# A change to a kernel

A Trainium2 kernel in raw Bass. Each change is traced through the code before it is run; then its result is given, and at the end why.

## The inputs

The reference program's inputs, by name, type and shape:

~~~text
L0_attn_x: float32 [16, 256, 128]
L0_attn_Wq: float32 [128, 128]
L0_attn_bq: float32 [128]
L0_attn_Wl: float32 [128, 32]
L0_attn_bl: float32 [32]
L0_attn_Wk: float32 [32, 128]
L0_attn_bk: float32 [128]
L0_attn_Wv: float32 [32, 128]
L0_attn_bv: float32 [128]
L0_attn_Wo: float32 [128, 128]
L0_attn_bo: float32 [128]
L0_ffn_w1_w: float32 [512, 128]
L0_ffn_w1_s: float32 [512]
L0_ffn_w2_w: float32 [512, 128]
L0_ffn_w2_s: float32 [512]
L0_ffn_h1_w: float32 [512, 512]
L0_ffn_h1_s: float32 [512]
L0_ffn_h2_w: float32 [512, 512]
L0_ffn_h2_s: float32 [512]
L0_ffn_w3_w: float32 [128, 512]
L0_ffn_w3_s: float32 [128]
L0_c: float32 [16, 128]
L0_wmod: float32 [128, 768]
L1_attn_Wq: float32 [128, 128]
L1_attn_Wk: float32 [128, 128]
L1_attn_Wv: float32 [128, 128]
L1_attn_Wo: float32 [128, 128]
L1_attn_bo: float32 [128]
L1_attn_betas: float32 [1, 4, 1, 1]
L1_attn_mem: float32 [4, 32, 32]
L1_attn_z: float32 [4, 32, 1]
L1_ffn_Wg: float32 [8, 128]
L1_ffn_bg: float32 [8]
L1_ffn_w1: float32 [8, 256, 128]
L1_ffn_w2: float32 [8, 128, 128]
L1_c: float32 [16, 128]
L1_wmod: float32 [128, 768]
~~~

## The kernel

This version passes the check below. Parts that the changes do not touch are left out, as marked.

~~~python
from contextlib import ExitStack
import concourse.bass as bass
from concourse import mybir
F32 = mybir.dt.float32
F32R = mybir.dt.float32r
BF16 = mybir.dt.bfloat16
ALU = mybir.AluOpType
ACT = mybir.ActivationFunctionType
AX = mybir.AxisListType
P = 128
B = 16
S = 256
D = 128
NT = S // P
# ... lines 15 to 21 left out
HROWS = P // 2
TERMS = [(0, 0), (0, 1), (1, 0), (1, 1), (0, 2), (2, 0)]
NB = 4
MAXROW = len(TERMS) * DH0
HALF = P // 2
SROWS = MAXROW + 3
PES = {"ln": 0, "max_turn": 2, "qk": 3, "O0": 5, "v": 8, "O1": 9, "back": 11, "out": 12, "turn_y": 14,
       "pv_s": (11, 15), "pv_t": (3, 7)}
DVE = {"negmax": 0, "stats": 2, "O0": 6, "O1": 10, "add": 15}
ACTS = {"hT": 0, "maxT": 1, "qk": 3, "v": 7, "OTn": 11, "y": 12, "OT_s": (11, 15), "OT_t": (3, 6)}
F = 512
FB = F // P
FFN_PLAN = [("w1", FB, 1, 0), ("w2", FB, 1, FB), ("h1", FB, FB, 2 * FB), ("h2", FB, FB, 2 * FB + FB * FB),
            ("w3", 1, FB, 2 * FB + 2 * FB * FB)]
FFN_BLOCKS = 2 * FB + 2 * FB * FB + FB
H1 = 4
# ... lines 38 to 47 stand in the diff
X_LOADED = 16 * X_LOADS
class Names:
    pass
def batch_valid(b):
    return not isinstance(b, int) or 0 <= b < B
def at_least(eng, sem, value):
    if isinstance(value, int) and value <= 0:
        return
    eng.wait_ge(sem, value)
# ... lines 57 to 59 left out
def tensors(nc, ctx, tag):
    def sb(name, shape, dt=F32):
        return ctx.enter_context(nc.sbuf_tensor(f"{tag}_{name}", shape, dt))
    def ps(name, shape, dt=F32):
        return ctx.enter_context(nc.psum_tensor(f"{tag}_{name}", shape, dt))
# ... lines 65 to 70 left out
    def sem(name):
        mine.append(nc.alloc_semaphore(f"{tag}_s_{name}"))
        return mine[-1]
    return sb, ps, sem
def prepare(nc, k, a):
    with ExitStack() as ctx:
        sb, ps, sem = tensors(nc, ctx, "prep")
# ... lines 78 to 93 left out
        p_c = ps("p_c", [P, 512])
# ... lines 95 to 116 left out
        block = ctx.enter_context(nc.Block())
        @block.sync
        def _(sp):
# ... lines 120 to 125 left out
            for to, of in loads:
                sp.dma_start(to, of).then_inc(small_loaded, 16)
            for half in range(2):
                rows = slice(half * HROWS, (half + 1) * HROWS)
# ... lines 130 to 133 left out
            for n, name in ((2, "L0_attn_bv"), (3, "L0_attn_bo")):
                sp.dma_start(cols[:, n:n + 1], a[name].rearrange("(d o) -> d o", o=1)).then_inc(small_loaded, 16)
            for n, name in enumerate(("L0_wmod", "L1_wmod")):
                sp.dma_start(wmod[:, n, :], a[name]).then_inc(wmod_loaded, 16)
            per = B * NT // X_LOADS
            for n in range(X_LOADS):
                part = slice(n * per, (n + 1) * per)
                sp.dma_start(k.X[:, part, :], x_view[:, part, :]).then_inc(k.x_loaded, 16)
            sp.wait_ge(k.x_loaded, X_LOADED)
        SMALL = 16 * 14
        @block.gpsimd
        def _(pool):
            pool.memset(k.ident[:], 0.0).then_inc(zeroed, 1)
            pool.wait_ge(zeroed, 1)
            pool.affine_select(out=k.ident[:], in_=k.ident[:], compare_op=ALU.not_equal, fill=1.0, base=0,
                               pattern=[[-1, P]], channel_multiplier=1).then_inc(ident_ready, 1)
            pool.wait_ge(ident_ready, 1)
            pool.tensor_copy(k.ident16[:], k.ident[:]).then_inc(ident_ready, 1)
            pool.memset(k.minus_half[:], -0.5)
            pool.memset(k.memz[:], 0.0)
            for r in range(NB):
                pool.memset(k.V[r][:, :, :, DH0 + 1:], 0.0)
                if r >= 2:
                    pool.memset(k.QK[r][:, :, 1, :], 1.0)
        @block.tensor
        def _(pe):
            pe.wait_ge(ident_ready, 1)
            pe.wait_ge(small_loaded, SMALL)
            for n in range(2):
                mm = pe.transpose(p_c[:, n * B:(n + 1) * B], c_nat[:, n, :], k.ident[0:B, 0:B])
            mm.then_inc(c_turned, 1)
            pe.transpose(p_w[0:LAT, 0:P], wl[:], k.ident[:]).then_inc(wl_turned, 1)
            pe.wait_ge(wlT_ready, 1)
            pe.wait_ge(perm_ready, 2)
            pe.matmul(p_v[:, 0:D], wlT[:], wk_perm[:], start=True, stop=True)
            pe.matmul(p_v[:, D:2 * D], wlT[:], wv[:], start=True, stop=True).then_inc(w_made, 1)
            pe.matmul(p_b[:, 0:1], wk_perm[:], lat_bias[:], start=True, stop=True)
            pe.matmul(p_b[:, 1:2], wv[:], lat_bias[:], start=True, stop=True).then_inc(bias_made, 1)
            pe.wait_ge(c_silu, 1)
            pe.wait_ge(wmod_loaded, 32)
            for n in range(2):
                for j in range(6):
                    at = (n * 6 + j) * B
                    mm = pe.matmul(p_mod[:, at:at + B], wmod[:, n, j * D:(j + 1) * D],
                                   silu_c[:, n * B:(n + 1) * B], start=True, stop=True)
            mm.then_inc(mod_made, 1)
            pe.wait_ge(bv_ready, 1)
            pe.matmul(p_c[:, 0:1], k.wo0[:], bv_col[:], start=True, stop=True).then_inc(bo_made, 1)
        @block.scalar
        def _(act):
            act.wait_ge(c_turned, 1)
            act.activation(tanh_c[:], p_c[:, 0:2 * B], ACT.Tanh, scale=0.5).then_inc(c_tanh, 1)
        @block.vector
        def _(dve):
# ... lines 188 to 199 left out
            dve.tensor_scalar(half_c[:], p_c[:, 0:2 * B], 0.5, None, ALU.mult).then_inc(c_half, 1)
            dve.wait_ge(c_half, 1)
            dve.scalar_tensor_tensor(out=silu_c[:], in0=tanh_c[:], scalar=1.0, in1=half_c[:],
                                     op0=ALU.add, op1=ALU.mult).then_inc(c_silu, 1)
# ... lines 204 to 209 left out
            dve.tensor_tensor(bv_col[:], p_b[:, 1:2], cols[:, 2:3], ALU.add).then_inc(bv_ready, 1)
            dve.wait_ge(bo_made, 1)
            dve.tensor_tensor(k.bo0[:], p_c[:, 0:1], cols[:, 3:4], ALU.add).then_inc(gate_step, 1)
            dve.wait_ge(mod_made, 1)
            dve.tensor_copy(k.mod[:], p_mod[:, 0:2 * 6 * B].rearrange("p (n j b) -> p n j b", n=2, j=6)).then_inc(gate_step, 1)
# ... lines 215 to 224 left out
            dve.scalar_tensor_tensor(out=g, in0=gate_sign[:], scalar=-1.0, in1=gate_abs[:],
                                     op0=ALU.add, op1=ALU.mult).then_inc(gate_step, 1)
            dve.wait_ge(gate_step, 5)
            dve.tensor_scalar(k.gbo0[:], k.mod[:, 0, GA, :], k.bo0[:, 0:1], None, ALU.mult)
def late_loads(k, a):
# ... lines 230 to 241 left out
    for h in range(H1):
        rows = slice(h * DH1, (h + 1) * DH1)
# ... lines 244 to 250 left out
def attention0(nc, k, a):
    with ExitStack() as ctx:
        sb, ps, sem = tensors(nc, ctx, "att0")
# ... lines 254 to 261 left out
        rest = sb("rest", [P, 2, S])
        parts = [sb(f"parts{n}", [P, 2, 3, S], BF16) for n in range(2)]
# ... lines 264 to 335 left out
        def pe_tiles(pe, max_of, scores_of):
# ... lines 337 to 347 left out
            for i in range(NT):
                if max_of is not None:
                    rows = head_rows(w, MAXROW)
# ... lines 351 to 354 left out
                if scores_of is not None:
                    rows = head_rows(sw, SROWS)
# ... lines 357 to 470 left out
        def dve_normalise_O(dve, b, u):
# ... lines 472 to 479 left out
            for i in range(NT):
                ins = dve.tensor_tensor(O[:, i, 8 * u:8 * u + 8, :].rearrange("p (g h) d -> p g h d", g=2),
# ... lines 482 to 525 left out
        def act_exp(act, b, t):
# ... lines 527 to 578 left out
        def sp_stack(sp, b, r):
            at_least(sp, scoredT, PAIRS * (b - NB + 1))
            at_least(sp, stacked, 16 * STACK_DMAS * b)
            for part, ready in enumerate((part0_ready, part1_ready, part2_ready)):
                sp.wait_ge(ready, b + 1)
                for n, of in enumerate(TERMS):
                    if max(of) != part:
                        continue
                    for w in range(2):
                        rows = slice(w * HALF + n * DH0, w * HALF + (n + 1) * DH0)
# ... lines 589 to 620 left out
        block = ctx.enter_context(nc.Block())
        @block.sync
        def _(sp):
            for n in range(WHOLE.start):
                sp_step(sp, n, n % NB)
            for turn in range(0, LOOPS):
                for r in range(NB):
                    sp_step(sp, turn * NB + (WHOLE.start + r), r)
            late = late_loads(k, a)
            assert len(late) == LATE_LOADS
            per_step = -(-len(late) // (LAST - WHOLE.stop))
            for n in range(WHOLE.stop, LAST):
                sp_step(sp, n, n % NB)
                for to, of in late[:per_step]:
                    sp.dma_start(to, of, allow_slow_non_contiguous=True).then_inc(k.late_loaded, 16)
                late = late[per_step:]
        @block.gpsimd
        def _(pool):
            pool_normalise(pool, 0)
            for n in range(WHOLE.start):
                pool_step(pool, n, n % NB)
            for turn in range(0, LOOPS):
                for r in range(NB):
                    pool_step(pool, turn * NB + (WHOLE.start + r), r)
            for n in range(WHOLE.stop, B):
                pool_step(pool, n, n % NB)
        @block.tensor
        def _(pe):
            for n in range(WHOLE.start):
                pe_step(pe, n, n % NB)
            for turn in range(0, LOOPS):
                for r in range(NB):
                    pe_step(pe, turn * NB + (WHOLE.start + r), r)
            for n in range(WHOLE.stop, LAST):
                pe_step(pe, n, n % NB)
        @block.scalar
        def _(act):
            for n in range(WHOLE.start):
                act_step(act, n, n % NB)
            for turn in range(0, LOOPS):
                for r in range(NB):
                    act_step(act, turn * NB + (WHOLE.start + r), r)
            for n in range(WHOLE.stop, LAST):
                act_step(act, n, n % NB)
        @block.vector
        def _(dve):
            dve_stats(dve, 0)
            for n in range(WHOLE.start):
                dve_step(dve, n, n % NB)
            for turn in range(0, LOOPS):
                for r in range(NB):
                    dve_step(dve, turn * NB + (WHOLE.start + r), r)
            for n in range(WHOLE.stop, LAST):
                dve_step(dve, n, n % NB)
def ffn_weights(nc, k, sb):
# ... lines 676 to 679 left out
    with ExitStack() as ctx:
        sbt, ps, sem = tensors(nc, ctx, "ffn0w")
# ... lines 682 to 685 left out
        ones = sbt("ones", [P, 1])
# ... lines 687 to 692 left out
        raw = k.raw_ffn
        scales = k.ffn_scales
        p_t = [ps(f"p_t{n}", [P, 4, P]) for n in range(4)]
# ... lines 696 to 708 left out
        block = ctx.enter_context(nc.Block())
        @block.tensor
        def _(pe):
            for g, (n, of, name, i) in enumerate(groups):
                pe.wait_ge(k.late_loaded, LATE_LOADED)
                at_least(pe, lo_ready, g - 3)
                for j, o in enumerate(of):
                    mm = pe.transpose(p_t[g % 4][:, j, :], raw[:, o, :], k.ident[:])
                mm.then_inc(turned, 1)
            pe.wait_ge(ones_ready, 1)
            pe.wait_ge(inexact_step, 2)
            pe.matmul(p_count[0:1, 0:1], inexact[:], ones[:], start=True, stop=True).then_inc(counted, 1)
        @block.gpsimd
        def _(pool):
            pool.memset(ones[:], 1.0).then_inc(ones_ready, 1)
        @block.scalar
        def _(act):
            def sum_lo(g):
                n, of, name, i = groups[g]
                act.wait_ge(lo_ready, g + 1)
                at_least(act, lo_summed, g // 2)
                act.activation(lo_abs[:], dest(name, i, "lo").bitcast(F32), ACT.Abs, accum_out=lo_sums[:, g:g + 1]
                               ).then_inc(lo_summed, 1)
            for g, (n, of, name, i) in enumerate(groups):
                act.wait_ge(turned, g + 1)
                act.activation(dest(name, i, "hi"), p_t[g % 4][:].rearrange("p j d -> p (j d)"), ACT.Copy
                               ).then_inc(hi_ready, 1)
                if g % 2 == 0 and g >= 2:
                    sum_lo(g - 1)
        @block.vector
        def _(dve):
            for g, (n, of, name, i) in enumerate(groups):
                dve.wait_ge(hi_ready, g + 1)
                dve.tensor_tensor(dest(name, i, "lo"), p_t[g % 4][:].rearrange("p j d -> p (j d)"),
                                  dest(name, i, "hi").bitcast(F32), ALU.subtract).then_inc(lo_ready, 1)
                if g % 2 == 0:
                    dve.wait_ge(lo_ready, g + 1)
                    dve.tensor_reduce(lo_sums[:, g:g + 1], dest(name, i, "lo").bitcast(F32), AX.X, ALU.add,
                                      apply_absolute_value=True).then_inc(lo_summed_dve, 1)
            dve.wait_ge(lo_summed_dve, (len(groups) + 1) // 2)
            dve.wait_ge(lo_summed, len(groups) // 2)
            dve.tensor_reduce(lo_sum[:], lo_sums[:], AX.X, ALU.add).then_inc(inexact_step, 1)
            dve.wait_ge(inexact_step, 1)
            dve.tensor_scalar(inexact[:], lo_sum[:], 0.0, None, ALU.not_equal).then_inc(inexact_step, 1)
            dve.wait_ge(counted, 1)
            dve.tensor_copy(k.rows_inexact[:], p_count[0:1, 0:1])
            dve.wait_ge(k.late_loaded, LATE_LOADED)
            dve.scalar_tensor_tensor(out=k.ab_scale[:], in0=scales[:, 0, :], scalar=0.5, in1=scales[:, 1, :],
                                     op0=ALU.mult, op1=ALU.mult)
            dve.tensor_scalar(k.half_s1[:], scales[:, 0, :], 0.5, None, ALU.mult)
            dve.tensor_scalar(k.w3_gate[:], k.mod[:, 0, GB, :], k.w3_scale[:, 0:1], None, ALU.mult)
# ... lines 760 to 762 left out
    mm = pe.matmul(out, w_hi, x_lo, start=False, stop=last and w_lo_is_zero)
# ... lines 764 to 766 left out
def layer_norm_steps(nc, k, sb, sem, tag=""):
# ... lines 768 to 778 left out
    def dve_stats(dve, b):
        if not isinstance(b, int) or b >= 1:
            wait_apart(dve, k, n.xn_ready, b)
        for i in range(NT):
            dve.bn_stats(n.stats[:, i, :], k.X[:, bass.ds(b * NT + i, 1), :]).then_inc(n.stats_step, 1)
# ... lines 784 to 789 left out
        dve.tensor_scalar(n.var_eps[:], n.meanvar[:, :, 1], EPS, None, ALU.add).then_inc(n.var_ready, 1)
# ... lines 791 to 808 left out
def ffn0(nc, k):
    with ExitStack() as ctx:
        sb, ps, sem = tensors(nc, ctx, "ffn0s")
# ... lines 812 to 883 left out
        def pe_step(pe, n, r, exact):
# ... lines 885 to 910 left out
            for group in groups_of(n):
                pe.wait_ge(u_ready, HB * B)
# ... lines 913 to 928 left out
        def act_u_hi(act, b, r, q):
            act.wait_ge(u_ready, HB * b + q + 1)
            at_least(act, h1_made, HB * (b - 1))
            act.activation(u_hi[r][:, 2 * q:2 * q + 2, :], u[q][:], ACT.Copy).then_inc(u_hi_ready, 1)
# ... lines 933 to 974 left out
        def dve_u(dve, b, r, q):
            dve.wait_ge(tanh_ready, HB * b + q + 1)
            at_least(dve, u_ready, HB * (b - 1) + q + 1)
            dve.scalar_tensor_tensor(out=gated[q][:], in0=tanh_a[q][:], scalar=1.0, in1=p_a[q][:],
                                     op0=ALU.add, op1=ALU.mult).then_inc(gated_ready, 1)
# ... lines 980 to 982 left out
            for m in range(2):
                ins = dve.scalar_tensor_tensor(out=u[q][:, m, :], in0=p_b[q][:, m, :],
# ... lines 985 to 987 left out
        def dve_lo(dve, b, r, q, ready, read, read_at, lo, hi, g_buf, lo_ready):
            dve.wait_ge(ready, HB * b + q + 1)
            at_least(dve, read, read_at)
            dve.tensor_tensor(lo[r][:, 2 * q:2 * q + 2, :], g_buf[q][:], hi[r][:, 2 * q:2 * q + 2, :].bitcast(F32),
                              ALU.subtract).then_inc(lo_ready, 1)
        def dve_step(dve, n, r):
# ... lines 994 to 1009 left out
            if batch_valid(n):
# ... lines 1011 to 1013 left out
                dve.tensor_tensor(h_lo[r][:], hT[:], h_hi[r][:].bitcast(F32), ALU.subtract).then_inc(h_lo_ready, 1)
# ... lines 1015 to 1022 left out
        block = ctx.enter_context(nc.Block())
        @block.gpsimd
        def _(pool):
            ln.pool_rstd(pool, 0)
            for b in range(1, B):
                ln.pool_rstd(pool, b)
# ... lines 1029 to 1037 left out
        def _(pe):
            rows_inexact = pe.value_load(k.rows_inexact[0:1, 0:1], min_val=0, max_val=P)
            with pe.If(rows_inexact == 0):
                pe_program(pe, exact=True)
            with pe.Else():
                pe_program(pe, exact=False)
        @block.scalar
        def _(act):
            for n in range(WHOLE0):
                act_step(act, n, n % 2)
            for turn in range(0, LOOPS):
                for r in range(2):
                    act_step(act, turn * 2 + (WHOLE0 + r), (WHOLE0 + r) % 2)
            for n in range(WHOLE0 + 2 * LOOPS, LAST):
                act_step(act, n, n % 2)
        @block.vector
        def _(dve):
            ln.dve_stats(dve, 0)
            ln.dve_normalise(dve, 0)
            for n in range(WHOLE0):
                dve_step(dve, n, n % 2)
            for turn in range(0, LOOPS):
                for r in range(2):
                    dve_step(dve, turn * 2 + (WHOLE0 + r), (WHOLE0 + r) % 2)
            for n in range(WHOLE0 + 2 * LOOPS, LAST):
                dve_step(dve, n, n % 2)
# ... lines 1064 to 1070 stand in the diff
    k.gbo1 = wsb("gbo1", [P, B])
    k.mask16 = wsb("mask16", [P, P], BF16)
    with ExitStack() as ctx:
        sb, ps, sem = tensors(nc, ctx, "att1w")
# ... lines 1075 to 1086 stand in the diff
        mask_ready = sem("mask_ready")
        block = ctx.enter_context(nc.Block())
        @block.gpsimd
        def _(pool):
            pool.memset(k.mask16[:], 0.0).then_inc(mask_ready, 1)
            pool.wait_ge(mask_ready, 1)
            pool.affine_select(out=k.mask16[:], in_=k.mask16[:], compare_op=ALU.is_ge, fill=MASKED, base=0,
                               pattern=[[-1, P]], channel_multiplier=1).then_inc(mask_ready, 1)
        @block.tensor
        def _(pe):
            pe.wait_ge(k.late_loaded, LATE_LOADED)
            for n in range(4):
                mm = pe.transpose(p_t[:, n, :], raw[:, n, :], k.ident[:])
            mm.then_inc(turned, 1)
            pe.transpose(p_g[:, 0:E], k.raw_g[:], k.ident[0:E, 0:E]).then_inc(wg_turned, 1)
        @block.scalar
        def _(act):
            act.wait_ge(k.late_loaded, LATE_LOADED)
            act.activation(tanh_b[:], beta[:], ACT.Tanh, scale=0.5).then_inc(tanh_ready, 1)
        @block.vector
        def _(dve):
            dve.wait_ge(tanh_ready, 1)
            dve.tensor_scalar(k.gate_m[:], tanh_b[:, 0:1], 0.5, 0.5, ALU.mult, ALU.add)
            dve.tensor_scalar(gate_a[:], tanh_b[:, 1:], -0.5, 0.5, ALU.mult, ALU.add).then_inc(gate_ready, 1)
            dve.wait_ge(k.late_loaded, LATE_LOADED)
            dve.wait_ge(gate_ready, 1)
            dve.tensor_scalar(k.memz[:, 0:D], k.memz[:, 0:D], k.gate_m[:, 0:1], None, ALU.mult)
            dve.tensor_scalar(k.gbo1[:], k.mod[:, 1, GA, :], bo[:, 0:1], None, ALU.mult)
            dve.wait_ge(turned, 1)
            for n, name in enumerate(("wq1", "wk1", "wv1", "wo1")):
                if name == "wv1":
                    dve.tensor_tensor(k.w[name][:].rearrange("p (h d) -> p h d", h=H1),
                                      p_t[:, n, :].rearrange("p (h d) -> p h d", h=H1),
# ... lines 1120 to 1131 stand in the diff
    with ExitStack() as ctx:
        sb, ps, sem = tensors(nc, ctx, "att1")
# ... lines 1134 to 1136 left out
        gating = gating_steps(k, sem, 0, EARLY * NT)
# ... lines 1138 to 1163 left out
        p_t = [ps(f"p_t{n}", [P, 512]) for n in range(2)]
# ... lines 1165 to 1188 left out
        probT_ready = sem("probT_ready")
# ... lines 1190 to 1200 left out
        beats_cleared = sem("beats_cleared")
        h_hi_ready = sem("h_hi_ready")
# ... lines 1203 to 1208 stand in the diff
            pe.wait_ge(k_lo_ready, m + 1)
            pe.wait_ge(q_lo_ready, m + 1)
            at_least(pe, exped, 2 * m - 1 + i)
            rows = slice(i * P, (i + 1) * P)
            for h in range(H1):
                out = bank[:, h, :]
                pe.matmul(out, q_hi[o][:, h, rows], k_hi[o][:, 0:keys], start=True, stop=False, skip_group_check=True)
                pe.matmul(out, q_hi[o][:, h, rows], k_lo[o][:, 0:keys], start=False, stop=False, skip_group_check=True)
                pe.matmul(out, q_lo[o][:, h, rows], k_hi[o][:, 0:keys], start=False, stop=False, skip_group_check=True)
                mm = pe.matmul(bank[:, h, keys - P:keys], k.ident16[:], k.mask16[:], start=False, stop=True,
                               skip_group_check=True)
            mm.then_inc(scored, 1)
        def pe_step(pe, n, r):
            f, m, t, y, w = n, n - 1, n - 3, n - 4, n - 6
# ... lines 1223 to 1228 stand in the diff
                        at_least(pe, logits_ready, w)
                    for h in range(2):
                        pe.transpose(p_t[g][:, h * S:h * S + P], prob0[o][:, 2 * g + h, :], k.ident[:])
                        mm = pe.transpose(p_t[g][:, h * S + P:(h + 1) * S], prob1[o][:, 2 * g + h, 0:P], k.ident[:])
# ... lines 1233 to 1256 left out
            if batch_valid(t):
                pe.wait_ge(probT_ready, 3 * t + 1)
# ... lines 1259 to 1263 left out
            if batch_valid(t):
# ... lines 1265 to 1269 left out
                pe.wait_ge(probT_ready, 3 * t + 3)
                pe.wait_ge(v_ready, t + 1)
                for j, (keys, q0) in enumerate(((probT0, 0), (probT1, P))):
                    for h in range(H1):
                        rows = slice(h * DH1, (h + 1) * DH1)
# ... lines 1275 to 1287 left out
            if batch_valid(y):
# ... lines 1289 to 1296 left out
                for i in range(NT):
                    mm = pe.transpose(p_m[:, i * P:(i + 1) * P], yT[:, i * P:(i + 1) * P], k.ident[:])
                mm.then_inc(y_turned, 1)
            if batch_valid(w):
                pe.wait_ge(hT2_ready, w + 1)
                pe.wait_ge(probT_ready, 3 * of_batches(t + 1) - (1 if batch_valid(t) else 0))
                at_least(pe, logits_ready, w)
                for i in range(NT):
# ... lines 1305 to 1310 stand in the diff
                at_least(pe, x_added, y + 1)
                for i in range(NT):
                    mm = pe.matmul(p_m[:, i * D:(i + 1) * D], hT[o][:, i * P:(i + 1) * P], k.w["wv1"][:],
                                   start=True, stop=True)
                mm.then_inc(v_made, 1)
        def act_exp(act, m, o, i, bank, prob):
# ... lines 1317 to 1323 left out
        def act_step(act, n, r):
            f, m, t, y, w = n, n - 1, n - 3, n - 4, n - 6
            o = (r + 1) % 2
            if batch_valid(t):
                for g in range(2):
                    act.wait_ge(probs_turned, 3 * t + g + 1)
                    at_least(act, pv_made, t)
                    act.activation(probT0[:, 2 * g:2 * g + 2, :], p_t[g][:].rearrange("p (h q) -> p h q", h=2), ACT.Copy
                                   ).then_inc(probT_ready, 1)
            if batch_valid(y):
                act.wait_ge(y_made, y + 1)
                at_least(act, y_turned, y)
                act.activation(yT[:], p_n[:, 0:S], ACT.Identity, bias=k.gbo1[:, bass.ds(y, 1)],
                               scale=k.mod[:, 1, GA, bass.ds(y, 1)]).then_inc(yT_ready, 1)
            if batch_valid(f):
                act.wait_ge(ln.xn_turned, f + 1)
                at_least(act, v_made, m)
                act.activation(hT[r][:], p_m[:, 0:S], ACT.Identity, bias=k.mod[:, 1, SA, bass.ds(f, 1)],
                               scale=k.mod[:, 1, CA, bass.ds(f, 1)]).then_inc(hT_ready, 1)
# ... lines 1343 to 1345 left out
                act.activation(qT[:], p_n[:, 0:S], ACT.Copy).then_inc(qT_ready, 1)
                at_least(act, k_lo_ready, f)
                act.activation(kT[:], p_n[:, S:2 * S], ACT.Copy).then_inc(kT_ready, 1)
            if isinstance(n, int) and n == EARLY + 7:
                gating.act_exp(act)
            if batch_valid(t):
                act.wait_ge(probs_turned, 3 * t + 3)
                act.activation(probT1[:], p_t[0][:].rearrange("p (h q) -> p h q", h=H1), ACT.Copy).then_inc(probT_ready, 1)
# ... lines 1354 to 1363 left out
            if batch_valid(f):
                act.wait_ge(kT_ready, f + 1)
                at_least(act, scored, 2 * m)
                act.activation(k_hi[r][:], kT[:], ACT.Copy).then_inc(k_hi_ready, 1)
                act.wait_ge(q_min_ready, f + 1)
                at_least(act, sq_ready, f)
                act.activation(q_exp[:], q_min[:], ACT.Exp).then_inc(q_exp_ready, 1)
            if batch_valid(t):
# ... lines 1372 to 1377 stand in the diff
                at_least(act, pv_made, n - 2)
                act.activation(V[o][:], p_m[:, 0:NT * D].rearrange("p (i d) -> p i d", i=NT), ACT.Copy
                               ).then_inc(v_ready, 1)
        def dve_max(dve, m, i, bank):
            dve.wait_ge(scored, 2 * m + i + 1)
            at_least(dve, exped, 2 * m)
            dve.tensor_reduce(rowmax[:, i, :], bank[:], AX.X, ALU.max).then_inc(maxed, 1)
            dve.wait_ge(maxed, 2 * m + i + 1)
            dve.tensor_scalar(negmax[:, i, :], rowmax[:, i, :], -1.0, None, ALU.mult).then_inc(negmax_ready, 1)
        def dve_step(dve, n, r):
# ... lines 1388 to 1400 left out
            if batch_valid(f):
# ... lines 1402 to 1405 left out
                for h in range(H1):
                    rows = slice(h * DH1, (h + 1) * DH1)
# ... lines 1408 to 1413 left out
            if batch_valid(f):
                dve.wait_ge(k_hi_ready, f + 1)
                dve.tensor_tensor(k_lo[r][:], kT[:], k_hi[r][:].bitcast(F32), ALU.subtract).then_inc(k_lo_ready, 1)
# ... lines 1417 to 1424 left out
            if batch_valid(m):
                dve.wait_ge(a_made, m + 1)
                dve.tensor_scalar(den[:], read[:, :, D:D + H1], 1e-6, None, ALU.add).then_inc(den_ready, 1)
            if batch_valid(y):
                dve.wait_ge(y_turned, y + 1)
                x = k.X[:, bass.ds(y * NT, NT), :]
                dve.tensor_tensor(x, x, p_m[:, 0:S].rearrange("p (i d) -> p i d", i=NT), ALU.add).then_inc(x_added, 1)
# ... lines 1432 to 1434 left out
            if batch_valid(w):
                dve.wait_ge(logits_made, w + 1)
                dve.tensor_tensor(k.logits[:, bass.ds(w * NT, NT), :],
                                  p_t[1][:, 0:NT * E].rearrange("p (i e) -> p i e", i=NT),
                                  k.bg[:].unsqueeze(1).to_broadcast([P, NT, E]), ALU.add).then_inc(logits_ready, 1)
            if batch_valid(m):
                dve.wait_ge(rden_ready, m + 1)
                at_least(dve, pv_made, n - 2)
                for i in range(NT):
                    ins = dve.tensor_tensor(A[o][:, i], read[:, i, 0:D].rearrange("p (h d) -> p h d", h=H1),
                                            rden[:, i, :].unsqueeze(2).to_broadcast([P, H1, DH1]), ALU.mult)
                ins.then_inc(A_ready, 1)
            if batch_valid(f):
                dve.wait_ge(q_hi_ready, f + 1)
                for h in range(H1):
                    rows = slice(h * DH1, (h + 1) * DH1)
                    ins = dve.tensor_tensor(q_lo[r][rows, h, :], qT[rows, :], q_hi[r][rows, h, :].bitcast(F32),
# ... lines 1452 to 1455 left out
            if batch_valid(f):
                dve.wait_ge(q_exp_ready, f + 1)
                at_least(dve, a_made, m)
                dve.scalar_tensor_tensor(out=sq[r][:], in0=qT[:], scalar=0.0, in1=q_exp[:], op0=ALU.max, op1=ALU.add
                                         ).then_inc(sq_ready, 1)
            if isinstance(n, int) and n == EARLY + 6:
                dve.wait_ge(logits_ready, EARLY)
                dve.wait_ge(beats_cleared, 1)
# ... lines 1464 to 1471 stand in the diff
                ln.pool_rstd(pool, n + 1)
            if batch_valid(z):
# ... lines 1474 to 1482 left out
        block = ctx.enter_context(nc.Block())
        def walk(eng, step, last=LAST):
            for n in range(WHOLE0):
                step(eng, n, n % 2)
            for turn in range(0, LOOPS):
                for r in range(2):
# ... lines 1489 to 1494 stand in the diff
                pool.memset(q_hi[n][:].bitcast(F32), 0.0)
                ins = pool.memset(q_lo[n][:].bitcast(F32), 0.0)
# ... lines 1497 to 1503 stand in the diff
            pe.wait_ge(cleared, 1)
            walk(pe, pe_step)
        @block.scalar
        def _(act):
            walk(act, act_step)
        @block.vector
        def _(dve):
            dve.wait_ge(cleared, 1)
# ... lines 1512 to 1520 stand in the diff
    hi_ready = sem("moe_hi_ready")
    lo_ready = sem("moe_lo_ready")
# ... lines 1523 to 1535 left out
    def act_group(act, g):
        act.wait_ge(turned, g + 1)
        act.activation(dest(g, "hi"), bank(g), ACT.Copy).then_inc(hi_ready, 1)
    def dve_group(dve, g):
        dve.wait_ge(hi_ready, g + 1)
# ... lines 1541 to 1546 stand in the diff
    k.weight = wsb("weight", [P, TILES_ALL, E])
    k.beats = wsb("beats", [P, TILES_ALL, E, E])
# ... lines 1549 to 1563 stand in the diff
    logits, top, shifted, weight, rank = (x[:, tiles] for x in (k.logits, k.top, k.shifted, k.weight, k.rank))
    def then(dve, ins):
        g.count += 1
        ins.then_inc(g.chain, 1)
        dve.wait_ge(g.chain, g.count)
    def dve_rank(dve):
# ... lines 1570 to 1572 left out
        for e in range(E):
            for lo, hi, op in ((0, e, ALU.is_ge), (e + 1, E, ALU.is_gt)):
                if hi > lo:
                    ins = dve.tensor_tensor(k.beats[:, tiles, e, lo:hi], logits[:, :, lo:hi],
# ... lines 1577 to 1579 left out
    def act_exp(act):
        act.wait_ge(g.shifted_ready, 1)
        act.activation(weight, shifted, ACT.Exp).then_inc(g.weight_ready, 1)
    def dve_weigh(dve):
        total, rtotal = k.total[:, tiles], k.rtotal[:, tiles]
        dve.wait_ge(g.weight_ready, 1)
        then(dve, dve.scalar_tensor_tensor(out=weight, in0=rank, scalar=TOP - 0.5, in1=weight,
# ... lines 1587 to 1631 stand in the diff
        LAG = 3
        RING = 4
        act_g = [sb(f"act_g{n}", [P, U]) for n in range(2)]
        act_u = [sb(f"act_u{n}", [P, U]) for n in range(2)]
        z = [sb(f"z{n}", [P, U]) for n in range(RING)]
        z_hi = [sb(f"z_hi{n}", [P, U], F32R) for n in range(RING)]
        z_lo = [sb(f"z_lo{n}", [P, U], F32R) for n in range(RING)]
# ... lines 1639 to 1648 stand in the diff
        prod_ready = sem("prod_ready")
        z_ready = sem("z_ready")
# ... lines 1651 to 1668 left out
        def pe_turn(pe, u):
            pe.wait_ge(yT_ready, u + 1)
            at_least(pe, x_added, u)
            for j in range(UT):
                mm = pe.transpose(p_m[:, j * P:(j + 1) * P], yT[:, j * P:(j + 1) * P], k.ident[:])
            mm.then_inc(y_turned, 1)
# ... lines 1675 to 1684 stand in the diff
                if e >= LAG:
                    pe_down(pe, u, e - LAG)
# ... lines 1687 to 1690 left out
        def act_hi(act, u, e):
            i = u * E + e
            act.wait_ge(z_ready, i + 1)
            at_least(act, down_made, i - RING + 1)
            act.activation(z_hi[e % RING][:], z[e % RING][:], ACT.Copy).then_inc(z_hi_ready, 1)
# ... lines 1696 to 1714 left out
        def dve_add(dve, u):
            dve.wait_ge(y_turned, u + 1)
            x = k.X[:, bass.ds(u * UT, UT), :]
            dve.tensor_tensor(x, x, p_m[:].rearrange("p (t d) -> p t d", t=UT), ALU.add).then_inc(x_added, 1)
        def dve_unit(dve, u, first=False):
            for e in range(E):
                i = u * E + e
                dve.wait_ge(silu_ready, i + 1)
# ... lines 1723 to 1731 stand in the diff
            for e in range(E):
                i = u * E + e
                pool.wait_ge(z_hi_ready, i + 1)
                at_least(pool, down_made, i - RING + 1)
                pool.tensor_tensor(z_lo[e % RING][:], z[e % RING][:], z_hi[e % RING][:].bitcast(F32), ALU.subtract
                                   ).then_inc(z_lo_ready, 1)
        x_out = out.rearrange("b (i p) d -> p (b i) d", p=P)
        block = ctx.enter_context(nc.Block())
        @block.gpsimd
        def _(pool):
            pool_unit(pool, 0)
            for u in range(1, UNITS):
                pool_unit(pool, u)
        @block.tensor
        def _(pe):
            pe_unit(pe, 0, first=True)
            for u in range(1, UNITS):
                pe_unit(pe, u)
            for e in range(E - LAG, E):
                pe_down(pe, UNITS - 1, e)
            pe_turn(pe, UNITS - 1)
        @block.scalar
        def _(act):
            act_unit(act, 0, first=True)
            for u in range(1, UNITS):
                act_unit(act, u)
            act_hi(act, UNITS - 1, E - 1)
            act_y(act, UNITS - 1)
        @block.vector
        def _(dve):
            dve_unit(dve, 0, first=True)
            for u in range(1, UNITS):
                dve_unit(dve, u)
            dve_add(dve, UNITS - 1)
# ... lines 1766 to 1771 stand in the diff
            sp.wait_ge(stored, 16 * UNITS)
def build(nc, a, out):
    k = Names()
    k.w = {}
    with ExitStack() as ctx:
        sb, ps, sem = tensors(nc, ctx, "top")
        k.X = sb("X", [P, B * NT, D])
        k.ident = sb("ident", [P, P])
        k.ident16 = sb("ident16", [P, P], BF16)
        k.minus_half = sb("minus_half", [P, 8])
        k.mod = sb("mod", [P, 2, 6, B])
        k.wq0, k.wk0, k.wv0, k.wo0 = (sb(f"w{x}0", [P, D]) for x in "qkvo")
        k.bq0, k.bk0, k.bo0 = (sb(f"b{x}0", [P, 1]) for x in "qko")
        k.gbo0 = sb("gbo0", [P, B])
        k.ffn_scales = sb("ffn_scales", [P, 4, FB])
        k.ab_scale = sb("ab_scale", [P, FB])
# ... lines 1788 to 1796 stand in the diff
        k.beta = sb("beta", [P, 1 + H1])
# ... lines 1798 to 1803 stand in the diff
            k.QK = [wsb(f"QK{n}", [P, PAIRS, 2, S], BF16) for n in range(NB)]
            k.V = [wsb(f"V{n}", [P, NT, H0, 32]) for n in range(NB)]
            prepare(nc, k, a)
            attention0(nc, k, a)
        wsb, _, _ = tensors(nc, ctx, "w")
        attention1_weights(nc, k, wsb)
# ... lines 1810 to 1844 left out
~~~

## The check

Each version is built for the chip and then run in the instruction-level simulator with its race detector on. The run must end, and the outputs must be finite and agree with the reference within bounds. A version can fail by a data race, a semaphore race, a deadlock, NaN or inf, wrong values, a read of memory that it has not written, or a refusal by the build. The simulator fills memory that was never written with NaN and refuses most reads of bytes that still belong to an earlier tile.

## Change 1, to the kernel above

~~~diff
--- before.py
+++ after.py
@@ -38,10 +38,14 @@
 DH1 = D // H1
 E = 8
 TOP = 2
-CP = 3
+CT_TILES = 16
+CT_GROUPS = B * NT // CT_TILES
 TILES_ALL = B * NT
-EARLY = 12
+EARLY = 8
 MOE_GU_GROUPS = 2 * E // 4
+U = 2 * S
+UNITS = B * S // U
+UT = U // P
 LATE_LOADS = 32
 LATE_LOADED = 16 * LATE_LOADS
 X_LOADS = 4
@@ -1064,7 +1068,6 @@
 MASKED = -1e30
 def attention1_weights(nc, k, wsb):
     k.wg = wsb("wg", [P, E])
-    k.sel16 = wsb("sel16", [P, E, P], BF16)
     for name in ("wq1", "wk1", "wv1", "wo1"):
         k.w[name] = wsb(name, [P, D])
     k.gate_m = wsb("gate_m", [P, 1])
@@ -1075,12 +1078,9 @@
         raw, beta, bo = k.raw_att1, k.beta, k.bo1
         tanh_b = sb("tanh_b", [P, 1 + H1])
         gate_a = sb("gate_a", [P, H1])
-        sel = sb("sel", [P, E])
-        ones = sb("ones", [P, P])
         p_t = ps("p_t", [P, 4, D])
         p_g = ps("p_g", [P, 512])
         wg_turned = sem("wg_turned")
-        sel_step = sem("sel_step")
         turned = sem("turned")
         tanh_ready = sem("tanh_ready")
         gate_ready = sem("gate_ready")
@@ -1120,12 +1120,6 @@
                                       gate_a[:].unsqueeze(2).to_broadcast([P, H1, DH1]), ALU.mult)
                 else:
                     dve.tensor_copy(k.w[name][:], p_t[:, n, :])
-            dve.memset(ones[:], 1.0).then_inc(sel_step, 1)
-            dve.tensor_reduce(sel[:], k.ident[:, 0:CP * E].rearrange("p (c e) -> p e c", e=E), AX.X, ALU.add
-                              ).then_inc(sel_step, 1)
-            dve.wait_ge(sel_step, 2)
-            for e in range(E):
-                dve.tensor_scalar(k.sel16[:, e, :], ones[:], sel[:, e:e + 1], None, ALU.mult)
             dve.wait_ge(wg_turned, 1)
             dve.tensor_copy(k.wg[:], p_g[:, 0:E])
 def attention1(nc, k):
@@ -1203,6 +1197,8 @@
         h_lo_ready = sem("h_lo_ready")
         logits_made = sem("logits_made")
         logits_ready = sem("logits_ready")
+        comb_turned = sem("comb_turned")
+        comb_ready = sem("comb_ready")
         def of_batches(x):
             return min(x, B) if isinstance(x, int) else x
         def pe_scores(pe, m, o, i, bank, keys):
@@ -1223,6 +1219,8 @@
             o = (r + 1) % 2
             if batch_valid(t):
                 pe.wait_ge(probs_ready, t + 1)
+                if n == EARLY + 9:
+                    pe.wait_ge(comb_ready, 1)
                 for g in range(2):
                     at_least(pe, probT_ready, 3 * t - g)
                     if g == 1:
@@ -1305,6 +1303,11 @@
                     mm = pe.matmul(p_t[1][:, i * E:(i + 1) * E], hT2[:, i * P:(i + 1) * P], k.wg[:],
                                    start=True, stop=True)
                 mm.then_inc(logits_made, 1)
+            if n == EARLY + 8:
+                pe.wait_ge(gating.combined, 1)
+                pe.wait_ge(probT_ready, 3 * (t + 1))
+                pe.transpose(p_t[0][:, 0:P], k.weight[:, 0:CT_TILES].rearrange("p t e -> p (t e)"), k.ident[:]
+                             ).then_inc(comb_turned, 1)
             if batch_valid(m):
                 if batch_valid(f):
                     pe.wait_ge(hT_ready, f + 1)
@@ -1372,6 +1375,9 @@
                 act.wait_ge(pv_made, t + 1)
                 at_least(act, y_made, t)
                 act.activation(OT[:], p_o[:, 0:S], ACT.Copy).then_inc(OT_ready, 1)
+            if n == EARLY + 8:
+                act.wait_ge(comb_turned, 1)
+                act.activation(k.cT[:, 0, :], p_t[0][:, 0:P], ACT.Copy).then_inc(comb_ready, 1)
             if batch_valid(m):
                 act_exp(act, m, o, 1, p_s1, prob1)
                 act.wait_ge(v_made, m + 1)
@@ -1464,8 +1470,6 @@
                 gating.dve_rank(dve)
             if isinstance(n, int) and n == EARLY + 7:
                 gating.dve_weigh(dve)
-            if isinstance(n, int) and n == EARLY + 8:
-                gating.dve_split(dve)
         def pool_step(pool, n, r):
             s, z = n - 2, n - 5
             if batch_valid(n + 1):
@@ -1489,6 +1493,13 @@
                     step(eng, turn * 2 + (WHOLE0 + r), (WHOLE0 + r) % 2)
             for n in range(WHOLE0 + 2 * LOOPS, last):
                 step(eng, n, n % 2)
+        @block.sync
+        def _(sp):
+            sp.wait_ge(comb_ready, 1)
+            store_combine(sp, k, 0)
+            sp.wait_ge(k.c_stored, 16)
+            for u in range(2):
+                load_combine(sp, k, u)
         @block.gpsimd
         def _(pool):
             for n in range(2):
@@ -1497,7 +1508,6 @@
             ins.then_inc(cleared, 1)
             ln.pool_rstd(pool, 0)
             pool.memset(k.beats[:], 0.0).then_inc(beats_cleared, 1)
-            pool.memset(k.comb16[:], 0.0)
             walk(pool, pool_step, B + 5)
         @block.tensor
         def _(pe):
@@ -1512,9 +1522,6 @@
             ln.dve_stats(dve, 0)
             ln.dve_normalise(dve, 0)
             walk(dve, dve_step)
-U = 2 * S
-UNITS = B * S // U
-UT = U // P
 def moe_weight_steps(k, sem, banks):
     w = Names()
     turned = sem("moe_turned")
@@ -1541,6 +1548,13 @@
         dve.tensor_tensor(dest(g, "lo"), bank(g), dest(g, "hi").bitcast(F32), ALU.subtract).then_inc(lo_ready, 1)
     w.pe_group, w.act_group, w.dve_group = pe_group, act_group, dve_group
     return w
+def store_combine(sp, k, g):
+    rows = k.c_dram.rearrange("t e q -> (t e) q")
+    sp.dma_start(rows[g * P:(g + 1) * P, :], k.cT[:, g, :]).then_inc(k.c_stored, 16)
+def load_combine(sp, k, u):
+    for j in range(UT):
+        of_tile = k.c_dram[u * UT + j:u * UT + j + 1].to_broadcast([P, E, P])
+        sp.dma_start(k.cb[u % 2][:, :, j * P:(j + 1) * P], of_tile).then_inc(k.c_loaded[u % 2], 16)
 def gating_tensors(k, wsb):
     k.top = wsb("top", [P, TILES_ALL])
     k.shifted = wsb("shifted", [P, TILES_ALL, E])
@@ -1549,15 +1563,15 @@
     k.rank = wsb("rank", [P, TILES_ALL, E])
     k.total = wsb("total", [P, TILES_ALL])
     k.rtotal = wsb("rtotal", [P, TILES_ALL])
-    k.wrest = wsb("wrest", [P, TILES_ALL, E])
-    k.wparts = wsb("wparts", [P, TILES_ALL, CP, E], BF16)
-    k.comb16 = wsb("comb16", [P, TILES_ALL, P], BF16)
+    k.cT = wsb("cT", [P, CT_GROUPS, P])
+    k.cb = [k.raw[:, n * E * UT:(n + 1) * E * UT, :].rearrange("p b d -> p (b d)").rearrange("p (e q) -> p e q", e=E)
+            for n in range(2)]
 def gating_steps(k, sem, t0, t1):
     g = Names()
     g.chain = sem("gating_chain")
     g.shifted_ready = sem("gating_shifted_ready")
     g.weight_ready = sem("gating_weight_ready")
-    g.parts_ready = sem("gating_parts_ready")
+    g.combined = sem("gating_combined")
     g.count = 0
     tiles = slice(t0, t1)
     shape = [P, t1 - t0, E]
@@ -1587,45 +1601,35 @@
                                            op0=ALU.is_lt, op1=ALU.mult))
         then(dve, dve.tensor_reduce(total, weight, AX.X, ALU.add))
         then(dve, dve.reciprocal(rtotal, total))
-        then(dve, dve.tensor_tensor(weight, weight, rtotal.unsqueeze(2).to_broadcast(shape), ALU.mult))
-    def dve_split(dve):
-        rest, parts = k.wrest[:, tiles], k.wparts[:, tiles]
-        then(dve, dve.tensor_copy(parts[:, :, 0, :], weight))
-        then(dve, dve.tensor_tensor(rest, weight, parts[:, :, 0, :], ALU.subtract))
-        then(dve, dve.tensor_copy(parts[:, :, 1, :], rest))
-        dve.tensor_tensor(parts[:, :, 2, :], rest, parts[:, :, 1, :], ALU.subtract).then_inc(g.parts_ready, 1)
-    g.dve_rank, g.act_exp, g.dve_weigh, g.dve_split = dve_rank, act_exp, dve_weigh, dve_split
+        dve.tensor_tensor(weight, weight, rtotal.unsqueeze(2).to_broadcast(shape), ALU.mult).then_inc(g.combined, 1)
+    g.dve_rank, g.act_exp, g.dve_weigh = dve_rank, act_exp, dve_weigh
     return g
 def router(nc, k, wsb):
     with ExitStack() as ctx:
         sb, ps, sem = tensors(nc, ctx, "router")
         g = gating_steps(k, sem, EARLY * NT, TILES_ALL)
-        p_c = [ps(f"p_c{n}", [P, 4, P], BF16) for n in range(2)]
+        p_c = ps("p_c", [P, P])
         comb_turned = sem("comb_turned")
         comb_ready = sem("comb_ready")
         block = ctx.enter_context(nc.Block())
+        @block.sync
+        def _(sp):
+            sp.wait_ge(comb_ready, 1)
+            store_combine(sp, k, 1)
+            sp.wait_ge(k.c_stored, 32)
         @block.tensor
         def _(pe):
-            for u in range(TILES_ALL // 4):
-                if 4 * u + 4 > EARLY * NT:
-                    pe.wait_ge(g.parts_ready, 1)
-                at_least(pe, comb_ready, u - 1)
-                for j in range(4):
-                    mm = pe.transpose(p_c[u % 2][0:CP * E, j, :],
-                                      k.wparts[:, 4 * u + j].rearrange("p c e -> p (c e)"), k.ident16[:])
-                mm.then_inc(comb_turned, 1)
+            pe.wait_ge(g.combined, 1)
+            pe.transpose(p_c[:], k.weight[:, CT_TILES:].rearrange("p t e -> p (t e)"), k.ident[:]).then_inc(comb_turned, 1)
         @block.scalar
         def _(act):
             g.act_exp(act)
-            for u in range(TILES_ALL // 4):
-                act.wait_ge(comb_turned, u + 1)
-                act.activation(k.comb16[0:CP * E, 4 * u:4 * u + 4, :], p_c[u % 2][0:CP * E], ACT.Copy
-                               ).then_inc(comb_ready, 1)
+            act.wait_ge(comb_turned, 1)
+            act.activation(k.cT[:, 1, :], p_c[:], ACT.Copy).then_inc(comb_ready, 1)
         @block.vector
         def _(dve):
             g.dve_rank(dve)
             g.dve_weigh(dve)
-            g.dve_split(dve)
 def experts(nc, k, out):
     with ExitStack() as ctx:
         sb, ps, sem = tensors(nc, ctx, "moe")
@@ -1639,10 +1643,8 @@
         yT = sb("yT", [P, U])
         p_g = [ps(f"p_g{n}", [P, U]) for n in range(2)]
         p_u = [ps(f"p_u{n}", [P, U]) for n in range(2)]
-        p_c = [ps(f"p_c{n}", [P, U]) for n in range(2)]
         p_y = ps("p_y", [P, U])
         p_m = ps("p_m", [P, U])
-        c_made = sem("c_made")
         gate_made = sem("gate_made")
         up_made = sem("up_made")
         silu_ready = sem("silu_ready")
@@ -1675,10 +1677,7 @@
         def pe_unit(pe, u, first=False):
             for e in range(E):
                 i = u * E + e
-                at_least(pe, z_ready, i - 1)
-                pe.matmul(p_c[e % 2][:], k.sel16[:, e, :],
-                          k.comb16[:, bass.ds(u * UT, UT), :].rearrange("p t q -> p (t q)"), start=True, stop=True
-                          ).then_inc(c_made, 1)
+                at_least(pe, prod_ready, i - 1)
                 for c, bank, made in ((0, p_g[e % 2], gate_made), (1, p_u[e % 2], up_made)):
                     split_product(pe, bank[:], (k.w["gu_hi"][:, e, c, :], k.w["gu_lo"][:, e, c, :]),
                                   (tokens(k.h_hi, u), tokens(k.h_lo, u)), True, True).then_inc(made, 1)
@@ -1723,9 +1722,10 @@
                 dve.wait_ge(up_made, i + 1)
                 dve.tensor_tensor(act_u[e % 2][:], act_g[e % 2][:], p_u[e % 2][:], ALU.mult).then_inc(prod_ready, 1)
                 dve.wait_ge(prod_ready, i + 1)
-                dve.wait_ge(c_made, i + 1)
+                if e == 0:
+                    dve.wait_ge(k.c_loaded[u % 2], 16 * UT * (u // 2 + 1))
                 at_least(dve, z_lo_ready, i - RING + 1)
-                dve.tensor_tensor(z[e % RING][:], act_u[e % 2][:], p_c[e % 2][:], ALU.mult).then_inc(z_ready, 1)
+                dve.tensor_tensor(z[e % RING][:], act_u[e % 2][:], k.cb[u % 2][:, e, :], ALU.mult).then_inc(z_ready, 1)
                 if e == LAG + 2 and not first:
                     dve_add(dve, u - 1)
         def pool_unit(pool, u):
@@ -1766,6 +1766,9 @@
         @block.sync
         def _(sp):
             for u in range(0, UNITS):
+                if u + 2 < UNITS:
+                    sp.wait_ge(z_ready, (u + 1) * E)
+                    load_combine(sp, k, u + 2)
                 sp.wait_ge(x_added, u + 1)
                 at = bass.ds(u * UT, UT)
                 sp.dma_start(x_out[:, at, :], k.X[:, at, :]).then_inc(stored, 16)
@@ -1788,9 +1791,10 @@
         k.half_s1 = sb("half_s1", [P, FB])
         k.w3_scale = sb("w3_scale", [P, 1])
         k.w3_gate = sb("w3_gate", [P, B])
-        k.raw_ffn = sb("raw_ffn", [P, FFN_BLOCKS, D])
-        k.raw_att1 = sb("raw_att1", [P, 4, D])
-        k.raw_moe = sb("raw_moe", [P, 3 * E, D])
+        k.raw = sb("raw", [P, FFN_BLOCKS + 4 + 3 * E, D])
+        k.raw_ffn = k.raw[:, 0:FFN_BLOCKS, :]
+        k.raw_att1 = k.raw[:, FFN_BLOCKS:FFN_BLOCKS + 4, :]
+        k.raw_moe = k.raw[:, FFN_BLOCKS + 4:, :]
         k.raw_g = sb("raw_g", [E, D])
         k.bg = sb("bg", [P, E])
         k.bo1 = sb("bo1", [P, 1])
@@ -1798,6 +1802,9 @@
         k.memz = sb("memz", [P, D + H1])
         k.x_loaded = sem("x_loaded")
         k.late_loaded = sem("late_loaded")
+        k.c_stored = sem("c_stored")
+        k.c_loaded = [sem(f"c_loaded{n}") for n in range(2)]
+        k.c_dram = nc.dram_tensor("combine", (TILES_ALL, E, P), F32, kind="Internal").ap()
         k.waits_passed = sem("waits_passed")
         with ExitStack() as phase:
             wsb, _, _ = tensors(nc, phase, "att0p")
~~~

### Trace

1. Hunks in the diff's order.
   - Constants: CT_TILES=16, CT_GROUPS=2, EARLY 12→8; U=512, UNITS=8, UT=4 move up.
   - attention1_weights: `sel16`, `sel`, `ones`, `sel_step` go.
   - attention1: new `comb_turned`, `comb_ready`; a PE transpose into `p_t[0]` and an ACT copy to `k.cT[:, 0, :]` at n=EARLY+8; a PE wait at EARLY+9; a sync program; the `dve_split` call and the `comb16` memset go.
   - Helpers `store_combine`, `load_combine`; `k.cT`; `k.cb`, two views of `k.raw`.
   - gating: `parts_ready` becomes `combined`.
   - router: one transpose, one ACT copy, one store.
   - experts: `p_c`, `c_made` go; the PE bank wait becomes `prod_ready`; DVE multiplies by `k.cb`; sync loads ahead.
   - build: three raw tensors become slices of `k.raw`; `c_stored`, `c_loaded`, `c_dram` added.

2. Shapes. TILES_ALL=32, and 16 tiles × E=8 is 128 rows, so `k.weight[:, 0:CT_TILES]` flattens to [128,128]. EARLY*NT=16 equals CT_TILES, so attention1 ranks tiles 0–15 and router 16–31. The transpose puts (t,e) on partitions and token q on columns, which matches `"t e q -> (t e) q"` rows 0–127 and 128–255. The load takes tile u*4+j as [1,8,128], broadcast to [128,8,128]; the destination `k.cb[..][:, :, j*P:(j+1)*P]` has the same shape. Each cb spans 32 blocks × 128 = 4096 = 8 × 512. Shapes and indices agree.

3. Do the special steps still run at EARLY=8? The loops use Python `range`, so n is an integer. Logits of batch 7 come at n=7+6=13. DVE ranks at the end of step 14 after `logits_ready, EARLY`; ACT exponentiates in step 15 after `shifted_ready`; DVE weighs at the end of step 15. PE at n=16 waits `gating.combined, 1`, put on the last multiply that writes `weight`. The removed code ran at EARLY+8=20, so step 16 lies inside the walk. In step 15 batch f=15 is still active, so ACT's wait falls between working steps, but it needs only the end of DVE step 14. No cycle appears there.

4. Can PE overwrite `p_t[0]` at n=16 while ACT still reads it? Here t=13, and `pe.wait_ge(probT_ready, 3 * (t + 1))` asks for 42. ACT reaches 42 with the `probT1` copy, its last read of `p_t[0]` in that step before the new copy to `k.cT`. The copy stands before ACT's `comb_turned` wait, and PE already needed 3t+3=42 for the product. The logits use `p_t[1]`, another 2 KiB bank. At n=17, t=14 is valid and PE waits `comb_ready, 1` before transposing into `p_t[0]`. Both directions close.

5. Can PE and ACT block each other at n=16? ACT holds at `comb_turned` before `act_exp(m, ..., 1)` and the V copy. PE before the new transpose needs `yT_ready` and `probT_ready`, made earlier in ACT's step, and `hT2_ready`. The producer of hT2 stands in lines left out. The V copy, printed after the new ACT wait, needs `v_made`, made after PE's w block. No printed line makes hT2 depend on what follows the ACT wait. PE's waits on `exped` for i=1 ask only for 2m, the earlier batches. The printed chain goes forward.

6. Who still uses bytes that `k.cb` takes? `k.raw` has 44+4+24=72 blocks: ffn 0–43, att1 44–47, moe 48–71. cb[0] covers 0–31 and cb[1] covers 32–63, so the first 16 moe blocks are covered and 64–71 are not. MOE_GU_GROUPS=4 groups of four make exactly 16 blocks, suggesting gate/up blocks come first. The FFN and att1 transposes are in earlier blocks. The uses of `moe_weight_steps` are left out; ffn0's `for group in groups_of(n)` looks like a tail job after all u values, but this is not shown. Printed lines show no read of blocks 48–63 after step 16. The suspicion stays open only in unseen lines.

7. DRAM ordering. The Trainium skill's DMA page says one queue does not order a DMA that reads another's output; the full completion count does. The sync program waits `comb_ready`, stores, then `sp.wait_ge(k.c_stored, 16)` before loading. Units 0 and 1 read tiles 0–7, rows 0–63. Router stores rows 128–255 and waits 32. Units 2 and 3 read group 0; units 4–7 read group 1, stored by then. Loads left flying out of attention1 touch neither router's rows nor other buffers printed there.

8. Load counts. Four DMAs per unit give 64. Unit 0 waits c_loaded[0] ≥ 64, unit 2 ≥ 128, unit 7 waits c_loaded[1] ≥ 16·4·4=256. Could unit 2's increments meet unit 0's wait? Sync issues unit 2 only after `z_ready` ≥ 8, past that wait. The same value proves the eight reads of cb[0] ended. Last: u=5 waits 48 and loads unit 7. Each load u+2 precedes the wait `x_added, u + 1`, which comes in unit u+1 at e=5 and needs only load u+1, issued one trip before. No deadlock.

9. What did the removed PE wait `z_ready, i - 1` protect? Besides the removed `p_c[e % 2]`, `p_g`/`p_u` of i−2: `prod_ready` ≥ i−1 means the product of i−2 has read `p_u` and `act_g`, and `act_g` depends on `p_g`. And `act_u[e % 2]`, read by z(i−2) and rewritten by prod(i)? DVE runs z(i−2), prod(i−1), then waits for `prod_ready` i before z(i−1). The Trainium skill's PSUM page calls the VectorE queue strict FIFO, so z(i−2) ends before prod(i). The z ring keeps its `z_lo_ready` wait.

10. Router and operands. Router's transpose reads tiles 16–31 after `combined`; `p_c` [128,128] fp32 is one bank, read by ACT after `comb_turned`; the store waits `comb_ready`. ACT writes both halves of cT before each is stored. The z multiply has two SBUF inputs from partition 0. SBUF shrinks: `comb16` 8 KiB, `sel16` 2 KiB and the parts leave, cT adds 1 KiB.

11. Forecast: a pass. The riskiest new access is the DMA into `k.cb[1]` over raw blocks 48–63 in attention1. The overlap ends exactly at block 64, and against printed reads it is ordered by `comb_ready` and later by `z_ready, (u + 1) * E`. The residual risk is a moe weight read in unseen lines.

Verdict before the run: it passes the check (chance of passing: 83 in 100).

### Result

The version passed the check. It also gave the right result on a Trainium2 chip.

## Why change 1 passed

A near version failed with a semaphore race:

~~~text
SemaphoreRace: DVE (I-17503) waits for semaphore $103 top_s_c_loaded >= 192, which can be met by SP (I-17809) (incremented it to 144), SP (I-17810) (incremented it to 160), SP (I-17811) (incremented it to 176), SP (I-17812) (incremented it to 192) and also by SP (I-17816) (incremented it to 208), SP (I-17817) (incremented it to 224), SP (I-17818) (incremented it to 240), SP (I-17819) (incremented it to 256): on hardware the wait may pass after either.
~~~

From that version to this one:

~~~diff
--- before.py
+++ after.py
@@ -1555,5 +1555,5 @@
     for j in range(UT):
         of_tile = k.c_dram[u * UT + j:u * UT + j + 1].to_broadcast([P, E, P])
-        sp.dma_start(k.cb[u % 2][:, :, j * P:(j + 1) * P], of_tile).then_inc(k.c_loaded, 16)
+        sp.dma_start(k.cb[u % 2][:, :, j * P:(j + 1) * P], of_tile).then_inc(k.c_loaded[u % 2], 16)
 def gating_tensors(k, wsb):
     k.top = wsb("top", [P, TILES_ALL])
@@ -1724,5 +1724,5 @@
                 dve.wait_ge(prod_ready, i + 1)
                 if e == 0:
-                    dve.wait_ge(k.c_loaded, 16 * UT * (u + 1))
+                    dve.wait_ge(k.c_loaded[u % 2], 16 * UT * (u // 2 + 1))
                 at_least(dve, z_lo_ready, i - RING + 1)
                 dve.tensor_tensor(z[e % RING][:], act_u[e % 2][:], k.cb[u % 2][:, e, :], ALU.mult).then_inc(z_ready, 1)
@@ -1804,5 +1804,5 @@
         k.late_loaded = sem("late_loaded")
         k.c_stored = sem("c_stored")
-        k.c_loaded = sem("c_loaded")
+        k.c_loaded = [sem(f"c_loaded{n}") for n in range(2)]
         k.c_dram = nc.dram_tensor("combine", (TILES_ALL, E, P), F32, kind="Internal").ap()
         k.waits_passed = sem("waits_passed")
~~~

The easiest place to break is the count of the combine loads. Two units' loads can be in flight at once: sync issues unit 3's four DMAs after `sp.wait_ge(z_ready, (u + 1) * E)` with u=1, that is 16. DVE's wait for unit 2 also comes only after unit 1's products, so nothing puts it ahead of those DMAs.

In the near version every load incremented one `top_s_c_loaded`. Its message shows DVE waiting for 192 = 16·4·3, unit 2's total. SP raises it to 144–192 with four increments, and four more, 208–256, can meet the same wait. By the arithmetic those are unit 3's. The DMA page of the Trainium skill gives the rule: engines finish independently, so a later DMA's increments can fill an earlier count; use one semaphore per in-flight slot.

This version has one per buffer: `.then_inc(k.c_loaded[u % 2], 16)` and `16 * UT * (u // 2 + 1)`. The next load on the same semaphore is unit u+2. It is issued after `z_ready` reaches (u+1)·8, which DVE reaches only past its wait for unit u. That value also shows the buffer's eight reads are done. The `z_ready` wait alone did not save the near version.

The trace in hindsight. Step 8 decided it: it asked whether unit 2's increments could meet unit 0's wait and closed that with `z_ready` ≥ 8. Recounted, 64, 128, 256 and 48 hold. It did not say that units 2 and 3 can be in flight together, which is why this version has two semaphores. Steps 5 and 6 rested on left-out lines (who makes hT2, when the expert weights are read from blocks 48–63), and the order of `act_g` in step 9 likewise. The simulator pass shows no failure of the checked kinds there, and the chip run gave the right result, but the lines themselves remain unseen.

To carry over. When a change double-buffers DMA loads, check whether the next slot's load can be issued before the consumer passes its wait for this slot and before this slot's load has completed; if so, and the wait names a count that either load's increments can meet, give each slot its own semaphore, and order the next load on that semaphore behind the wait or behind the increments that the wait counts.
